# A change to a kernel

A Trainium2 kernel in raw Bass. Each change is traced through the code before it is run; then its result is given, and at the end why.

## The inputs

From the reference program:

~~~python
kernel_name = 'mk_seq_postln_d4_jaxref_r8_1915d8'
~~~

The reference program's inputs, by name, type and shape:

~~~text
L0_attn_x: float32 [2, 1024, 128]
L0_attn_Wq: float32 [128, 128]
L0_attn_bq: float32 [128]
L0_attn_Wk: float32 [128, 128]
L0_attn_bk: float32 [128]
L0_attn_Wv: float32 [128, 128]
L0_attn_bv: float32 [128]
L0_attn_Wo: float32 [128, 128]
L0_attn_bo: float32 [128]
L0_ffn_W_exp: float32 [128, 512]
L0_ffn_b_exp: float32 [512]
L0_ffn_up_weights: float32 [9, 256, 2, 2]
L0_ffn_up_bias: float32 [512]
L0_ffn_down_weights: float32 [9, 256, 2, 2]
L0_ffn_W_con: float32 [512, 128]
L0_ffn_b_con: float32 [128]
L0_ffn_down_bias: float32 [128]
L1_attn_qkv_w: float32 [3072, 128]
L1_attn_out_w: float32 [128, 1024]
L1_attn_bias_p: float32 [16, 1, 1]
L1_attn_bias_a: float32 [16, 1, 1]
L1_attn_rope_freqs: float32 [32]
L1_ffn_wqkv: float32 [2, 128, 1536]
L1_ffn_q_scale: float32 [2, 64]
L1_ffn_k_scale: float32 [2, 64]
L1_ffn_wo: float32 [2, 512, 128]
L1_ffn_ln_g: float32 [2, 128]
L1_ffn_ln_b: float32 [2, 128]
L1_ffn_w1: float32 [2, 128, 682]
L1_ffn_b1: float32 [2, 682]
L1_ffn_w2: float32 [2, 341, 128]
L1_ffn_b2: float32 [2, 128]
L2_attn_Wq: float32 [128, 128]
L2_attn_Wk: float32 [128, 128]
L2_attn_Wv: float32 [128, 128]
L2_attn_Wo: float32 [128, 128]
L2_attn_bo: float32 [128]
L2_attn_denom_bias: float32 [1, 16, 1, 1]
L2_ffn_w_in: float32 [512, 128]
L2_ffn_w_out: float32 [128, 256]
L2_ffn_w1: float32 [512, 128]
L2_ffn_w2: float32 [8, 128, 256]
L2_ffn_wg: float32 [2, 128]
L2_ffn_we: float32 [8, 128]
L2_ffn_gb: float32 [2]
L2_ffn_eb: float32 [8]
L3_attn_Wq: float32 [128, 128]
L3_attn_Wk: float32 [128, 128]
L3_attn_Wv: float32 [128, 128]
L3_attn_Wo: float32 [128, 128]
L3_attn_bo: float32 [128]
L3_ffn_w_router: float32 [8, 128]
L3_ffn_W1: float32 [8, 512, 128]
L3_ffn_b1: float32 [8, 512]
L3_ffn_W2: float32 [8, 128, 512]
L3_ffn_b2: float32 [8, 128]
L3_ffn_Ws1: float32 [512, 128]
L3_ffn_bs1: float32 [512]
L3_ffn_Ws2: float32 [128, 512]
L3_ffn_bs2: float32 [128]
~~~

## The kernel

This version passes the check below. Parts that the changes do not touch are left out, as marked.

~~~python
from contextlib import ExitStack
import numpy as np
import concourse.bass as bass
from concourse import mybir
F32 = mybir.dt.float32
BF16 = mybir.dt.bfloat16
ALU = mybir.AluOpType
ACT = mybir.ActivationFunctionType
AX = mybir.AxisListType
ds = bass.ds
P = 128
B, L, C = 2, 1024, 128
TPB = L // P
# ... lines 14 to 21 left out
    def __init__(self, sem, per, step=1):
        self.sem, self.per, self.step = sem, per, step
# ... lines 24 to 29 left out
class Chain:
    def __init__(self, eng, events, it=0):
        self.eng, self.events, self.it, self.n = eng, events, it, 0
    def done(self, ins):
        ins.then_inc(self.events.sem, 1)
        self.n += 1
        return ins
    def wait(self):
        self.eng.wait_ge(self.events.sem, self.events.at(self.it, self.n - 1))
    def step(self, ins):
        self.done(ins)
        self.wait()
# ... lines 42 to 46 left out
class Count:
# ... lines 48 to 51 left out
    def done(self, ins):
        ins.then_inc(self.sem, 1)
        self.n += 1
        return ins
    def wait(self):
        self.eng.wait_ge(self.sem, self.n)
    def step(self, ins):
        self.done(ins)
        self.wait()
# ... lines 61 to 108 left out
class Norm:
# ... lines 110 to 127 left out
    def vector(self, dve, chain, it, e, slot, tile0, y, scale=None, normed=True, also=None, more=None,
               y_full=None, y_free=None, wait_y=True):
# ... lines 130 to 139 left out
    def vector_stats(self, dve, chain, it, e, slot, tile0, y, scale=None, normed=True, also=None, more=None,
                     y_full=None, y_free=None, wait_y=True):
# ... lines 142 to 168 left out
    def vector_scale(self, dve, chain, it, e, slot, tile0, normed=True):
# ... lines 170 to 179 left out
        for i in range(GROUP):
            ins = nc.vector.tensor_scalar(k.xn[:, slot, i * C:(i + 1) * C], res[:, i * C:(i + 1) * C],
                                          k.mv[:, slot, i, 0:1], k.rstd[:, slot, 2, i:i + 1],
                                          ALU.subtract, ALU.mult)
            if i < GROUP - 1:
                chain.done(ins)
        ins.then_inc(self.xn_ready.sem, 1)
# ... lines 187 to 251 left out
        own = sem("_own_dve")
# ... lines 253 to 316 left out
        own = k.sem(name + "_own_dve", ctx)
# ... lines 318 to 345 left out
        own = sem("_own_dve")
# ... lines 347 to 433 left out
def l0_attention(k, mats):
    nc, d = k.nc, k.dram
    with ExitStack() as ctx:
# ... lines 437 to 455 left out
        with ExitStack() as c2:
# ... lines 457 to 493 left out
            def _(act):
                for n, (kind, i) in enumerate(jobs[:QK_JOBS]):
                    bank = k.ps_out[n % 2]
                    act.wait_ge(proj_full, n + 1)
                    if kind == "q":
                        ins = nc.scalar.activation(qT[:, i * 512:(i + 1) * 512], bank[:, :], ACT.Identity,
                                                   bias=bqk[:, 0:1])
                    elif kind == "k":
                        w = min(512, B * XB - i * 512)
                        ins = nc.scalar.activation(kT[:, i * 512:i * 512 + w], bank[:, 0:w], ACT.Identity,
                                                   bias=bqk[:, 1:2])
                    ins.then_inc(proj_taken, 1)
                act.wait_ge(proj_taken, QK_JOBS)
            @block.vector
            def _(dve):
                dve.wait_ge(proj_taken, QK_JOBS)
                for n, (kind, i) in list(enumerate(jobs))[QK_JOBS:]:
                    dve.wait_ge(proj_full, n + 1)
                    v = v_own if kind == "v" else v_dil
                    nc.vector.tensor_tensor(v[:, GROUP * i:GROUP * (i + 1), :],
                                            k.ps_out[n % 2][:, :].rearrange("p (t c) -> p t c", c=C),
                                            bv[:, :].unsqueeze(1).broadcast_to([P, GROUP, C]), ALU.add
                                            ).then_inc(proj_taken, 1)
                dve.wait_ge(proj_taken, len(jobs))
        with ExitStack() as c2:
            sm = lambda n: k.sem("l0a_" + n, c2)
            U, HEADS_A_TURN, RING, LAG = 8, 2, 4, 3
            PER_HEAD = U // HEADS_A_TURN
            TURNS = L0_HEADS // HEADS_A_TURN
            s_full = [Signal(sm(f"scores_full{i}"), U // 2) for i in range(2)]
            s_free = [Signal(sm(f"scores_free{i}"), U // 2) for i in range(2)]
# ... lines 525 to 562 left out
            def wide(v, s, shape, a, b):
                return v[:, s, :, a:b].unsqueeze(3).broadcast_to(shape)
# ... lines 565 to 568 left out
            def _(pool):
                for s in (q_ready, e_full, hc):
                    s.start(pool)
                def mask(t, j, wait=True):
# ... lines 573 to 576 left out
                    for b in range(B):
                        if wait:
                            pool.wait_ge(s_full[1].sem, s_full[1].at(t, (PER_HEAD * j + 2 * b + 1) // 2 - U // 2))
                        nc.gpsimd.tensor_tensor(qm[:, j, b * L:(b + 1) * L], qT[:, b * L:(b + 1) * L],
                                                hcol[:, j:j + 1].broadcast_to([P, L]), ALU.mult
# ... lines 582 to 610 left out
            def _(pe):
                for s in (*s_full, *t_full, o_full):
                    s.start(pe)
                def body(t, plan):
                    for what, u, back in plan:
                        it, j, uu = t - back, u // PER_HEAD, u % PER_HEAD
                        if what == "S":
                            slot, b = u % 2, uu // 2
                            pe.wait_ge(s_free[slot].sem, s_free[slot].at(it, u // 2 - 1))
                            if uu % 2 == 0:
                                pe.wait_ge(q_ready.sem, q_ready.at(it, B * j + b))
                            for i in range(4):
                                tile = (4 * uu + i) % TPB
                                qs = qm[:, j, b * L + tile * P:b * L + (tile + 1) * P]
                                c0 = b * XB + tile * P
                                pe.matmul(k.ps_scores[slot][:, i * 256:i * 256 + P], qs,
                                          kT[:, c0 + PAD:c0 + PAD + P], start=True, stop=True)
                                mm = pe.matmul(k.ps_scores[slot][:, i * 256 + P:(i + 1) * 256], qs,
                                               kT[:, c0:c0 + (P - 1) * DIL + 1:DIL], start=True, stop=True)
                            mm.then_inc(s_full[slot].sem, 1)
# ... lines 631 to 649 left out
            def _(dve):
                for s in (*s_free, shifted, inv_ready, maxed, subbed, added):
                    s.start(dve)
                def body(t, plan):
                    for what, u, back in plan:
                        it, s = t - back, u % 2
                        eo, ed = groups(probs, u % RING)
                        if what == "S":
                            scores, sd = groups(k.ps_scores[s], s)
                            dve.wait_ge(s_full[s].sem, s_full[s].at(it, u // 2))
# ... lines 660 to 669 left out
                            dve.sem_inc(s_free[s].sem, 1)
# ... lines 671 to 704 left out
def turn(pe, k, probs, t_full, t_done, it, u, blocks=8, event=every):
# ... lines 706 to 712 left out
def take_turned(eng, k, probsT, t_full, t_done, it, u, half, blocks=8, event=every):
# ... lines 714 to 716 left out
    ins = eng.copy(out, src) if eng is k.nc.scalar else eng.tensor_copy(out, src)
    ins.then_inc(t_done[half].sem, 1)
# ... lines 719 to 766 left out
        own = Signal(sem("_own_dve"), HALVES * Norm.DVE_STEPS)
# ... lines 768 to 832 left out
def l1_attention(k):
    nc, d = k.nc, k.dram
    LEAD, QT = 6, TPB
    U = 2 * QT
    RING, T_LAG, V_LAG = 4, 2, 3
    PIECES = 8
    PIECE = TABLE // (PIECES // 2)
    with ExitStack() as ctx:
        sb = lambda n, s: k.sb("l1_" + n, s, ctx=ctx)
        y = sb("y", [P, TILES * C])
        with ExitStack() as c2:
# ... lines 844 to 863 left out
            with ExitStack() as c3:
# ... lines 865 to 884 left out
                def _(dve):
                    c = Count(dve, own)
                    v_ = nc.vector
                    dve.wait_ge(loaded, 32)
                    dve.wait_ge(made, 2)
                    c.done(v_.tensor_scalar(ap[:, :], ap[:, :], 0.01, None, ALU.max))
                    c.done(v_.tensor_copy(dist[:, :], ints[:, :]))
                    c.step(v_.tensor_copy(turns, posi[:, :]))
                    c.step(v_.tensor_scalar(ang, turns, freq[:, 0:1], None, ALU.mult))
                    c.step(v_.tensor_scalar(turns, ang, 1 / TWO_PI, ROUND, ALU.mult, ALU.add))
                    c.step(v_.tensor_scalar(turns, turns, ROUND, None, ALU.subtract))
                    for part in (PI_A, PI_B, PI_C):
                        c.step(v_.scalar_tensor_tensor(ang, turns, -part, ang, ALU.mult, ALU.add))
                    c.step(v_.tensor_scalar(ang, ang, 3.1415925, -3.1415925, ALU.min, ALU.max))
                    dve.wait_ge(roots, 4)
                    c.done(v_.tensor_scalar(rope[:, 3, :], rope[:, 1, :], freq[:, 1:2], None, ALU.mult))
                    c.done(v_.tensor_scalar(rope[:, 2, :], rope[:, 0, :], 1.0, None, ALU.mult))
                    c.step(v_.tensor_scalar(rope[:, 0, :], rope[:, 0, :], -0.125, None, ALU.mult))
                    c.step(v_.tensor_scalar(rope[:, 1, :], rope[:, 1, :], freq[:, 1:2], -0.125, ALU.mult, ALU.mult))
# ... lines 904 to 913 left out
            with ExitStack() as c3:
# ... lines 915 to 917 left out
                s_full = [Signal(sm(f"scores_full{j}"), QT) for j in range(2)]
                s_free = [Signal(sm(f"scores_taken{j}"), QT) for j in range(2)]
# ... lines 920 to 928 left out
                v_ready = Signal(sm("v_ready"), 2)
# ... lines 930 to 979 left out
                def lead_vector(dve, it, b, x, slot, free):
                    dve.wait_ge(qk_ready.sem, qk_ready.at(it, x - 2))
                    kind, half = x // 2, slice((x % 2) * 512, (x % 2 + 1) * 512)
# ... lines 983 to 994 left out
                def lead_scalar(act, it, b, x, slot, free):
                    nc.scalar.copy(v[:, b, (x - 4) * GROUP:(x - 3) * GROUP, :],
                                   slot[:, 0:512].rearrange("p (t c) -> p t c", c=P)).then_inc(v_ready.sem, 1)
                    act.wait_ge(v_ready.sem, v_ready.at(it, x - 4))
                    act.sem_inc(free, 1)
                def lead_pool(pool, it, b, x):
                    pool.wait_ge(prod.sem, prod.at(it, x))
                    pool.wait_ge(crossed[x % 2].sem, crossed[x % 2].at(it, 4 * (x // 2) + 3))
                    half = slice((x % 2) * 512, (x % 2 + 1) * 512)
# ... lines 1004 to 1020 left out
                with nc.Block() as block:
# ... lines 1022 to 1051 left out
                    def _(act):
                        for s in (logs, v_ready, bias_ready):
# ... lines 1054 to 1078 left out
                def _(pool):
                    p_full.start(pool)
                    def body(hp, odd, b, plan):
# ... lines 1082 to 1086 left out
                        for n, own, t, job, v_ in plan:
                            if own:
                                for j in range(2):
# ... lines 1090 to 1092 left out
                                    nc.gpsimd.tensor_tensor(p, p, rinv[:, u:u + 1].broadcast_to([P, L]), ALU.mult
# ... lines 1094 to 1098 left out
                def _(pe):
                    for s in (*s_full, lead_full, t_full, o_full, y_full):
                        s.start(pe)
                    def body(hp, odd, b, plan):
                        now = turn_of(hp, b)
                        lead = any(job and job[0] == "P" for _, _, _, job, _ in plan)
                        def scores(n):
# ... lines 1106 to 1112 left out
                            for j in range(2):
                                pe.wait_ge(s_free[j].sem, s_free[j].at(now, n - 1))
                            for i in range(2):
                                for j in range(2):
                                    rows = slice(j * L1_D, (j + 1) * L1_D)
# ... lines 1118 to 1120 left out
                                    if i == 1:
                                        mm.then_inc(s_full[j].sem, 1)
# ... lines 1123 to 1135 left out
                        def values(n, back):
# ... lines 1137 to 1139 left out
                            if n == 0:
                                pe.wait_ge(v_ready.sem, v_ready.at(it, 1))
# ... lines 1142 to 1152 left out
                        for n, own, t, job, v_ in plan:
# ... lines 1154 to 1157 left out
                            if job and own:
                                pe.wait_ge(s_free[0].sem, s_free[0].at(now, n))
# ... lines 1160 to 1173 left out
                            if v_:
                                values(*v_)
                    turns(pe, body)
                @block.vector
                def _(dve):
                    for s in (*s_free, lead_free, t_dve, inv_ready, y_free):
                        s.start(dve)
                    def body(hp, odd, b, plan):
# ... lines 1182 to 1185 left out
                        for n, own, t, job, v_ in plan:
                            if own:
                                c0 = L - P - n * P
                                for j in range(2):
                                    u = 2 * n + j
                                    dve.wait_ge(s_full[j].sem, s_full[j].at(now, n))
# ... lines 1192 to 1195 left out
                                    nc.vector.tensor_tensor_reduce(
                                        probs[:, n % RING, j, :], slots[j][:, :], nbias[:, odd, j, c0:c0 + L], 1.0,
                                        HUGE, ALU.add, ALU.min, nmax[:, u:u + 1]).then_inc(s_free[j].sem, 1)
# ... lines 1199 to 1221 left out
                def _(act):
# ... lines 1223 to 1225 left out
                    def body(hp, odd, b, plan):
# ... lines 1227 to 1233 left out
                        def exponent(n, j):
                            u = 2 * n + j
                            act.wait_ge(s_free[j].sem, s_free[j].at(now, n))
# ... lines 1237 to 1239 left out
                        for n, own, t, job, v_ in plan:
# ... lines 1241 to 1282 left out
def l1_local_attention(k, layer):
# ... lines 1284 to 1286 left out
    R_LAG, LAG, RING = 2, 3, 4
    with ExitStack() as ctx:
        oT = k.sb(name + "_oT", [P, PAIRS_, B * L], ctx=ctx)
        with ExitStack() as c2:
# ... lines 1291 to 1316 left out
            v_ready = Signal(sm("v_ready"), 2 * T)
# ... lines 1318 to 1326 left out
            s_full = Signal(sm("scores_full"), T)
            s_free = Signal(sm("scores_taken"), T)
# ... lines 1329 to 1341 left out
            def swapped(out, src, table):
                hf = F1_D // 2
                for lo, hi in ((0, hf), (hf, 0)):
                    yield (heads(out)[:, :, :, lo:lo + hf], heads(src)[:, :, :, hi:hi + hf],
                           table[:, :, lo:lo + hf].unsqueeze(2).broadcast_to([P, 2, F1_HEADS, hf]))
# ... lines 1347 to 1353 left out
            def _(pool):
# ... lines 1355 to 1360 left out
                with pool.Fori(0, B) as b:
                    for t in range(T):
# ... lines 1363 to 1366 left out
                        for a in range(2):
                            ins = nc.gpsimd.tensor_tensor(
                                heads(t1[:, s, :])[:, a, :, :], heads(qkn[:, s, :])[:, a, :, :],
                                tab[:, 0, t, a, :].unsqueeze(1).broadcast_to([P, F1_HEADS, F1_D]), ALU.mult)
                        ins.then_inc(first.sem, 1)
# ... lines 1372 to 1375 left out
                    for t in range(T):
                        pool.wait_ge(inv_ready.sem, inv_ready.at(b, t))
                        p3 = probs[:, t % RING, :].rearrange("p (h q) -> p h q", q=P)
                        nc.gpsimd.tensor_tensor(p3, p3, rinv[:, t, :].unsqueeze(2).broadcast_to([P, F1_HEADS, P]),
                                                ALU.mult).then_inc(p_full.sem, 1)
            @block.tensor
            def _(pe):
                for s in (qk_full, v_full, r_full, s_full, *t_full, o_full):
# ... lines 1384 to 1386 left out
                with pe.Fori(0, B) as b:
                    for t in range(T + R_LAG):
                        if t < T:
                            if t % (T // 2) == 0:
                                pe.wait_ge(h_ready.sem, h_ready.at(b, t // (T // 2)))
                            f = qk_free if t >= 2 else s_free
# ... lines 1393 to 1398 left out
                            for i, h in enumerate((before, own)):
                                f, e = (v_ready, 2 * t - 2 + i) if t else (o_free, i - 2)
# ... lines 1401 to 1416 left out
                    for what, t in plan:
                        if what == "S":
                            f, e = (s_free, t - 2) if t >= 2 else (qk_free, T - 2 + t)
# ... lines 1420 to 1428 left out
                            mm.then_inc(s_full.sem, 1)
# ... lines 1430 to 1435 left out
                        else:
                            for half in range(2):
                                pe.wait_ge(t_done[half].sem, t_done[half].at(b, t))
                            if t < 2:
                                pe.wait_ge(v_ready.sem, v_ready.at(b, 2 * T - 1))
# ... lines 1441 to 1454 left out
            def _(dve):
                for s in (summed, inverse, qk_free, second, s_free, max_ready, inv_ready, t_done[1], o_free):
                    s.start(dve)
                dve.wait_ge(w_loaded, 64)
                for a in range(2):
                    for qk in range(2):
                        nc.vector.tensor_tensor(tab[:, a, :, qk, :], tab[:, a, :, qk, :],
                                                scales[:, a, qk, :].unsqueeze(1).broadcast_to([P, T, F1_D]),
                                                ALU.mult).then_inc(tab_ready, 1)
                dve.wait_ge(tab_ready, 4)
                with dve.Fori(0, B) as b:
                    own = Chain(dve, inverse, b)
                    for t in range(T):
# ... lines 1468 to 1472 left out
                        if t < T:
# ... lines 1474 to 1478 left out
                            nc.vector.tensor_tensor(
                                qkn[:, s, :].rearrange("p (h e) -> p h e", e=F1_D),
                                k.ps_scores[s][:, :].rearrange("p (h e) -> p h e", e=F1_D),
                                rn[:, s, 1, :].unsqueeze(2).broadcast_to([P, 16, F1_D]), ALU.mult
# ... lines 1483 to 1485 left out
                            for out, src, table in swapped(sq[:, u % 2, :], qkn[:, u % 2, :], tab[:, 1, u, :, :]):
                                for a in range(2):
                                    ins = nc.vector.tensor_tensor(out[:, a], src[:, a], table[:, a], ALU.mult)
                            ins.then_inc(second.sem, 1)
                    dve.wait_ge(roped.sem, roped.at(b, T - 1))
                    for what, t in plan:
                        if what == "S":
                            dve.wait_ge(s_full.sem, s_full.at(b, t))
# ... lines 1494 to 1496 left out
                            nc.vector.tensor_tensor(
                                p3, k.ps_scores[t % 2][:, :].rearrange("p (h q) -> p h q", q=P),
                                mask[:, min(t, 1):min(t, 1) + 1, :].broadcast_to([P, F1_HEADS, P]), ALU.add
                                ).then_inc(s_free.sem, 1)
                            dve.wait_ge(s_free.sem, s_free.at(b, t))
# ... lines 1502 to 1515 left out
            def _(act):
                for s in (h_ready, squared, rooted, r_done, v_ready, e_full, t_done[0]):
                    s.start(act)
                with act.Fori(0, B) as b:
# ... lines 1520 to 1522 left out
                    for half in range(2):
                        c0, c1 = edges[half:half + 2]
                        for lo in (0, 64):
                            at = b * XB + (PAD - WINDOW - lo // 64 + c0)
                            ins = nc.scalar.activation(hs[lo:lo + 64, c0:c1], k.xT[lo:lo + 64, ds(at, c1 - c0)],
                                                       ACT.Copy)
                        ins.then_inc(h_ready.sem, 1)
                    for t in range(T + R_LAG):
                        if t < T:
# ... lines 1532 to 1536 left out
                            for i in range(2):
                                act.wait_ge(v_full.sem, v_full.at(b, 2 * t + i))
                                nc.scalar.copy(v[:, i, t, :], k.ps_out[i][:, :]).then_inc(v_ready.sem, 1)
# ... lines 1540 to 1543 left out
                        if t >= R_LAG:
                            r = t - R_LAG
                            act.wait_ge(r_full.sem, r_full.at(b, 2 * r))
                            for j in range(2):
                                rows = slice(j * F1_D, (j + 1) * F1_D)
                                ins = nc.scalar.copy(qT[rows, j, :, r * P:(r + 1) * P],
                                                     k.ps_turned[0][rows, :].rearrange("p (c q) -> p c q", q=P))
                            ins.then_inc(r_done.sem, 1)
# ... lines 1552 to 1555 left out
                    for what, t in plan:
                        if what == "S":
                            act.wait_ge(max_ready.sem, max_ready.at(b, t))
                            for h in range(F1_HEADS):
                                p1 = probs[:, t % RING, h * P:(h + 1) * P]
                                ins = nc.scalar.activation(p1, p1, ACT.Exp, bias=nmax[:, t % 2, h:h + 1],
                                                           accum_out=rsum[:, t, h:h + 1])
                            ins.then_inc(e_full.sem, 1)
# ... lines 1564 to 1568 left out
def l1_geglu(k, layer, x_in):
# ... lines 1570 to 1573 left out
    with ExitStack() as ctx:
# ... lines 1575 to 1603 left out
        own = Signal(sem("_own_dve"), HALVES * ((Norm.DVE_STEPS + 1 if last else 1) + 12))
# ... lines 1605 to 1696 left out
        def _(dve):
# ... lines 1698 to 1702 left out
            with dve.Fori(0, B) as b:
# ... lines 1704 to 1714 left out
                for g in range(HALVES):
                    dve.wait_ge(root.sem, root.at(b, g))
                    chain.step(nc.vector.reciprocal(rs[:, g, 2, :], rs[:, g, 1, :]))
                    for i in range(GROUP):
                        ins = nc.vector.tensor_scalar(hn[:, g, i * C:(i + 1) * C],
                                                      k.ps_turned[g][:, i * P:(i + 1) * P], mv[:, g, i, 0:1],
                                                      rs[:, g, 2, i:i + 1], ALU.subtract, ALU.mult)
                        if i < GROUP - 1:
                            chain.done(ins)
                    ins.then_inc(hn_ready.sem, 1)
# ... lines 1725 to 1737 left out
def small_head_attention(k, name, inputs, causal, denom, wo_dram, bo_dram, more_loads):
    nc, d = k.nc, k.dram
    H, D, PARTS = 16, 8, 3
    PAIRS_ALL = B * H // 2
    SETS = PAIRS_ALL // 2
    STEPS = 2 * TPB
    LEADS = 6 if causal else 5
    ROWS, MAX_ROW = PARTS * PARTS * D, 96
    R_ROWS = MAX_ROW + PARTS * TPB
    BUFS, RING = 3, 3
# ... lines 1748 to 1754 left out
    TURN_AT = {0: STEPS - 6, 1: 2}
    SET_AT = v_slot(TPB - 1) - STEPS + 4
    TURNS = PAIRS_ALL + 2
    first_query = (lambda kb: kb * P) if causal else (lambda kb: 0)
    seen = (lambda qt: (qt + 1) * P) if causal else (lambda qt: L)
    s_on = lambda t: t < PAIRS_ALL
    r_on = lambda t: 1 <= t <= PAIRS_ALL
    r_index = lambda t, n: (t - 1) * STEPS + n
    slot_of = lambda p, n: (p * STEPS + n) % SLOTS
    def values_at(t, n):
        out = []
        for back in (1, 2):
            p, kb = t - back, (n + (back - 1) * STEPS - v_slot(0)) // 2
            if 0 <= p < PAIRS_ALL and 0 <= kb < TPB and v_slot(kb) == n + (back - 1) * STEPS:
# ... lines 1769 to 1775 left out
    for t in range(TURNS):
        for n in range(STEPS):
            if s_on(t):
# ... lines 1779 to 1781 left out
            if s_on(t):
# ... lines 1783 to 1788 left out
    q_parts = nc.dram_tensor(f"{name}_parts_q", (PARTS, B * P, L), BF16, kind="Internal").ap()
    k_parts = nc.dram_tensor(f"{name}_parts_k", (B * P * PARTS, L), BF16, kind="Internal").ap()
    with ExitStack() as ctx:
# ... lines 1792 to 1794 left out
        with ExitStack() as c2:
# ... lines 1796 to 1798 left out
            tile_rows = sb("_tile_rows", [P, TPB])
            v = sb("_v", [P, B * C, TPB])
            acc = sb("_acc", [P, 2, 512])
            qs = sb("_q_rows", [P, BUFS, 2, L], BF16)
            ks = sb("_k_rows", [P, BUFS, 2, L], BF16)
            fill = sb("_fill", [P, L], BF16)
            vz = sb("_v_pair", [P, 2, 2, TPB, 32])
            rest = sb("_rest", [P, 2, 512])
            parts = sb("_parts", [P, 2, PARTS, B * L], BF16)
            pT = sb("_probs_T", [P, SLOTS, L])
            low = sb("_lowest", [P, 2, 4, TPB])
            low_b = sb("_low_bf16", [P, 2, 2, TPB], BF16)
            low_p = sb("_low_parts", [P, 2, 32])
            low_t = sb("_low_turned", [P, 2, 32])
            den = sb("_den", [P, 2, 32])
            if causal:
                eye, tri = sb("_eye", [P, P], BF16), sb("_tri", [P, P], BF16)
            sm = lambda n: k.sem(name + "_" + n, c2)
            loaded, consts, filled, made, moved = sm("w_loaded"), sm("consts"), sm("filled"), sm("made"), [
                sm(f"parts_moved{b}") for b in range(B)]
# ... lines 1819 to 1825 stand in the diff
                "x_biased", "extra_ready", "second_unset", "min_done"))
            block = c2.enter_context(nc.Block())
            ring = [k.ps_ring[:, i * 512:(i + 1) * 512] for i in range(RING)]
            r_slot, acc_bank = k.ps_scores, k.ps_out[0]
            p_bank = [k.ps_scores[i // 2][:, (i % 2) * 512:(i % 2 + 1) * 512] for i in range(4)]
            jobs = [(kind, i) for i in range(NG) for kind in range(2)] + [(2, i) for i in range(NG)]
            SPLIT = 2 * NG
            q_scale = -float(D ** -0.5)
            CONSTS = 4 if denom is not None else 3
            @block.sync
            def _(sp):
                def load(p):
                    i = p % BUFS
                    for j in range(2):
                        if p >= BUFS:
                            sp.wait_ge(r_full, r_index(p - BUFS + 1, step_of[j, TPB - 1]) + 1)
                        if p == PAIRS_ALL // 2:
                            sp.wait_ge(moved[1], 16 * (1 + PARTS))
                        r0 = p * (2 * D) + j * D
                        done = rows_ready[i][j]
                        sp.dma_start(ks[0:ROWS, i, j, :], k_parts[PARTS * r0:PARTS * (r0 + D), :].unsqueeze(0)
                                     .broadcast_to([PARTS, PARTS * D, L])).then_inc(done, 16)
                        for m in range(PARTS):
                            sp.dma_start(qs[m * PARTS * D:(m + 1) * PARTS * D, i, j, :],
                                         q_parts[m, r0:r0 + D, :].unsqueeze(0).broadcast_to([PARTS, D, L])
                                         ).then_inc(done, 16)
                def store(b):
                    tokens = slice(b * L, (b + 1) * L)
# ... lines 1854 to 1856 left out
                    k_batch = k_parts[b * P * PARTS:(b + 1) * P * PARTS, :].rearrange("(h s d) t -> s h d t", s=PARTS, d=D)
                    for i in range(PARTS):
                        sp.dma_start(k_batch[i], parts[:, 1, i, tokens]).then_inc(moved[b], 16)
                sp.dma_start(w[:, :], d[inputs]).then_inc(loaded, 16)
                sp.dma_start(tile_rows[:, :], d["tile_rows"]).then_inc(consts, 16)
                sp.dma_start(wo[:, :], d[wo_dram].rearrange("p o c -> p (o c)")).then_inc(consts, 16)
                sp.dma_start(bo[:, 0, :], d[bo_dram].rearrange("o c -> (o c)").partition_broadcast(P)).then_inc(consts, 16)
                if denom is not None:
                    sp.dma_start(extra[:, :], d[denom].partition_broadcast(P)).then_inc(consts, 16)
                sp.wait_ge(made, 2)
                for i in range(BUFS):
                    for j in range(2):
                        sp.dma_start(qs[ROWS:MAX_ROW, i, j, :], fill[ROWS:MAX_ROW, :]).then_inc(filled, 16)
                        sp.dma_start(ks[ROWS:R_ROWS, i, j, :], fill[ROWS:R_ROWS, :]).then_inc(filled, 16)
                store(0)
                sp.wait_ge(moved[0], 16 * (1 + PARTS))
# ... lines 1873 to 1877 left out
                for p in range(BUFS, PAIRS_ALL):
                    load(p)
            @block.gpsimd
            def _(pool):
# ... lines 1882 to 1885 left out
                g.memset(fill[MAX_ROW:P, :], -1.0).then_inc(made, 1)
# ... lines 1887 to 1889 left out
                own.done(g.memset(low_p[:, :, :], 0.0))
                for j in range(2):
                    g.memset(low[:, j, 1, :], HUGE).then_inc(unset, 1)
                if causal:
# ... lines 1894 to 1898 left out
                if causal:
# ... lines 1900 to 1905 left out
                    g.memset(extra[:, :], 1e-8).then_inc(extra_ready, 1)
                pool.wait_ge(consts, 16 * CONSTS)
                for i in range(NG):
                    x = k.x_tok[:, i * 512:(i + 1) * 512].rearrange("p (t c) -> p t c", c=C)
                    g.tensor_tensor(x, x, bo[:, :, :].broadcast_to([P, GROUP, C]), ALU.add).then_inc(x_biased, 1)
                def split(p, j):
                    pool.wait_ge(min_done, 2 * p + j + 1)
                    lo, lb, lp = low[:, j, :, :], low_b[:, j, :, :], low_p[:, j, :]
                    if p >= 1:
                        pool.wait_ge(max_rows, 2 * (p - 1) + j + 1)
                    own.done(g.memset(lo[:, 1, :], HUGE))
                    own.step(g.tensor_tensor(lb[:, 0, :], lo[:, 2, :], one, ALU.mult))
                    own.step(g.tensor_tensor(lp[:, 0:TPB], lb[:, 0, :], one, ALU.mult))
                    own.step(g.tensor_tensor(lo[:, 3, :], lo[:, 2, :], lp[:, 0:TPB], ALU.subtract))
                    own.step(g.tensor_tensor(lb[:, 1, :], lo[:, 3, :], one, ALU.mult))
# ... lines 1921 to 1926 stand in the diff
                    if p >= 2:
                        pool.wait_ge(v_done, (p - 1) * TPB)
                    for j in range(2):
                        at = p * (2 * D) + j * D
                        ins = g.tensor_copy(vz[:, c, j, :, 16 * c:16 * c + D].rearrange("p t d -> p d t"),
                                            v[:, at:at + D, :])
# ... lines 1933 to 1938 stand in the diff
                            diag = pT[:, slot_of(t - 1, n), kb * P:(kb + 1) * P]
                            g.affine_select(out=diag, in_=diag, compare_op=ALU.is_ge, fill=0.0, base=0,
                                            pattern=[[1, P]], channel_multiplier=-1).then_inc(cut, 1)
                        if r_on(t) and n == 0:
                            split(t - 1, 1)
                            values(t - 1)
                        if s_on(t) and n == TPB:
                            split(t, 0)
            @block.tensor
            def _(pe):
                pe.wait_ge(loaded, 16)
                for n, (kind, i) in enumerate(jobs):
                    bank = p_bank[n % 4]
                    if n >= 4:
# ... lines 1953 to 1962 left out
                def ring_bank(key):
                    m = place[key]
                    if m >= RING:
                        pe.wait_ge(s_free, freed[at_place[m - RING]])
                    return ring[m % RING]
                def scores(p, n, part):
                    j, qt = n // TPB, n % TPB
                    i, half = p % BUFS, seen(qt) // 2
                    if qt == 0 and part == 0:
                        pe.wait_ge(rows_ready[i][j], 64 * (p // BUFS + 1))
                    bank = ring_bank((("first", "second")[part], p, n))
                    last = seen(qt) - P
                    mm = pe.matmul(bank[:, 0:half], qs[0:ROWS, i, j, qt * P:(qt + 1) * P],
                                   ks[0:ROWS, i, j, part * half:(part + 1) * half], start=True, stop=not causal,
                                   skip_group_check=True)
                    if causal and (part + 1) * half > last:
# ... lines 1979 to 1982 left out
                    if part == 1:
                        mm.then_inc(s_full, 1)
                def shifted_scores(p, n, t):
                    j, kb = steps[n]
                    i = p % BUFS
                    m = r_index(t, n)
                    if kb == 0:
                        pe.wait_ge(max_rows, 2 * p + j + 1)
                    if m == 0:
                        pe.wait_ge(v_copied, NG)
                        pe.wait_ge(filled, 16 * 4 * BUFS)
                    if m >= 2:
                        pe.wait_ge(e_full, m - 1)
                    for half in range(2):
                        c0 = max(first_query(kb), half * 512)
                        if c0 < (half + 1) * 512:
                            mm = pe.matmul(r_slot[m % 2][:, c0:(half + 1) * 512],
                                           ks[0:R_ROWS, i, j, kb * P:(kb + 1) * P],
                                           qs[0:R_ROWS, i, j, c0:(half + 1) * 512], start=True, stop=True)
                    mm.then_inc(r_full, 1)
                def values(p, kb):
                    c = p % 2
                    if kb == 0:
                        pe.wait_ge(v_ready, p + 1)
                        if c == 0 and p >= 2:
                            pe.wait_ge(acc_taken, p // 2)
                    pe.wait_ge(cut if causal else e_full, p * STEPS + step_of[1, kb] + 1)
# ... lines 2010 to 2025 left out
                if causal:
                    pe.wait_ge(made, 3)
                for t in range(TURNS):
                    for n in range(STEPS):
                        if s_on(t):
                            scores(t, n, 0)
                        if r_on(t):
# ... lines 2033 to 2037 left out
                        if s_on(t):
                            scores(t, n, 1)
            @block.vector
            def _(dve):
                v_ = nc.vector
                own = Count(dve, own_dve)
                for n in range(SPLIT + 1):
                    if n < SPLIT:
                        kind, i = jobs[n]
                        c = slice(i * 512, (i + 1) * 512)
# ... lines 2048 to 2050 left out
                        v_.scalar_tensor_tensor(rest[:, n % 2, :], p_bank[n % 4], q_scale if kind == 0 else 1.0,
                                                parts[:, kind, 0, c], ALU.mult, ALU.subtract).then_inc(p_rest, 1)
                    if n >= 1:
                        kind, i = jobs[n - 1]
                        c = slice(i * 512, (i + 1) * 512)
                        dve.wait_ge(p_mid, n)
                        v_.tensor_tensor(parts[:, kind, 2, c], rest[:, (n - 1) % 2, :], parts[:, kind, 1, c],
                                         ALU.subtract).then_inc(p_low, 1)
                def lowest(p, n):
                    j, qt = n // TPB, n % TPB
                    half = seen(qt) // 2
                    a, b = (place[part, p, n] % RING for part in ("first", "second"))
                    dve.wait_ge(s_full, p * STEPS + n + 1)
                    if qt == 0 and p == 0:
                        dve.wait_ge(unset, j + 1)
                    if qt == 0 and p >= 1:
                        dve.wait_ge(low_ready, 2 * (p - 1) + j + 1)
                    if b - a == 1:
                        both = k.ps_ring[:, a * 512:(b + 1) * 512].rearrange("p (r c) -> p r c", r=2)[:, :, 0:half]
                        v_.tensor_reduce(low[:, j, 0, qt:qt + 1], both, AX.XY, ALU.min).then_inc(s_free, 2)
                    else:
                        for m in range(2):
                            v_.tensor_reduce(low[:, j, m, qt:qt + 1], ring[(a, b)[m]][:, 0:half], AX.X, ALU.min
                                             ).then_inc(s_free, 1)
                    if qt == TPB - 1:
# ... lines 2076 to 2094 stand in the diff
                        dve.wait_ge(extra_ready, 1)
                    bank = ring[place["set", s] % RING][:, :].rearrange(
                        "p (b j half c e) -> p b j half c e", b=GROUP, j=2, half=2, c=2)
                    h0, b_ = (s % 4) * 4, s // 4
                    dn = den[:, 0, :].rearrange("p (b j half c) -> p b j half c", j=2, half=2, c=2)
                    rc = den[:, 1, :].rearrange("p (b j half c) -> p b j half c", j=2, half=2, c=2)
                    for j in range(2):
                        for c in range(2):
                            h = h0 + 2 * c + j
                            own.done(v_.tensor_scalar(dn[:, :, j, :, c], bank[:, :, j, :, c, D], extra[:, h:h + 1], None,
                                                      ALU.add))
                    own.wait()
                    own.step(v_.reciprocal(den[:, 1, :], den[:, 0, :]))
                    for j in range(2):
                        for c in range(2):
                            h = h0 + 2 * c + j
                            ins = v_.tensor_tensor(
                                o_tok[:, b_ * TPB:(b_ + 1) * TPB, h * D:(h + 1) * D].rearrange(
                                    "p (half b) d -> p b half d", half=2),
                                bank[:, :, j, :, c, 0:D],
                                rc[:, :, j, :, c].unsqueeze(3).broadcast_to([P, GROUP, 2, D]), ALU.mult)
                    ins.then_inc(s_free, 1)
                for t in range(TURNS):
                    for n in range(STEPS):
                        if s_on(t):
                            lowest(t, n)
# ... lines 2121 to 2129 stand in the diff
                    if n < SPLIT:
                        kind, i = jobs[n]
                        c = slice(i * 512, (i + 1) * 512)
                        act.wait_ge(p_full, n + 1)
                        nc.scalar.activation(parts[:, kind, 0, c], p_bank[n % 4], ACT.Copy,
                                             scale=q_scale if kind == 0 else 1.0).then_inc(p_high, 1)
                    if n >= 1:
                        kind, i = jobs[n - 1]
                        c = slice(i * 512, (i + 1) * 512)
                        act.wait_ge(p_rest, n)
                        nc.scalar.activation(parts[:, kind, 1, c], rest[:, (n - 1) % 2, :], ACT.Copy).then_inc(p_mid, 1)
                for n in range(SPLIT, len(jobs)):
                    b, t0 = jobs[n][1] // 2, (jobs[n][1] % 2) * GROUP
                    act.wait_ge(p_full, n + 1)
                    nc.scalar.copy(v[:, b * C:(b + 1) * C, t0:t0 + GROUP],
                                   p_bank[n % 4].rearrange("p (t c) -> p c t", c=C)).then_inc(v_copied, 1)
                if denom is not None:
                    act.wait_ge(consts, 16 * CONSTS)
                    nc.scalar.activation(extra[:, :], extra[:, :], ACT.Exp).then_inc(extra_ready, 1)
                for t in range(TURNS):
                    for n in range(STEPS):
                        if r_on(t):
# ... lines 2152 to 2168 left out
        o_turned, o_taken, own = sem("_o_turned"), sem("_o_taken"), sem("_own_dve")
# ... lines 2170 to 2223 left out
def softmax_rows(dve, own, probs, scores, tmp, passes, acts, n):
# ... lines 2225 to 2227 left out
    v.tensor_tensor(probs, scores, tmp.unsqueeze(2).broadcast_to([P, T, E]), ALU.subtract).then_inc(passes, 1)
# ... lines 2229 to 2231 left out
    own.step(v.tensor_tensor(probs, probs, tmp.unsqueeze(2).broadcast_to([P, T, E]), ALU.mult))
def top_two(dve, own, gates, probs, rank, tmp, hit, scale):
    v = dve
    T, E = probs.shape[1], probs.shape[2]
    wide = tmp.unsqueeze(2).broadcast_to([P, T, E])
# ... lines 2237 to 2248 left out
def route(k, name, w_dram, b_dram, rank, gates, scale, groups):
    nc, d = k.nc, k.dram
    n_in = EXPERTS + groups
    with ExitStack() as ctx:
# ... lines 2253 to 2290 left out
        def _(dve):
# ... lines 2292 to 2296 left out
            if groups:
# ... lines 2298 to 2303 left out
                for g in range(groups):
                    e = lg[:, :, groups + g * per:groups + (g + 1) * per]
                    own.done(v.tensor_tensor(e, e, sel[:, :, g].unsqueeze(2).broadcast_to([P, TILES, per]), ALU.add))
                own.wait()
            softmax_rows(v, own, probs[:, :, :], lg[:, :, groups:n_in], tmp[:, :], passes, acts, 2 if groups else 1)
            if groups:
                own.step(v.tensor_tensor(probs[:, :, :], probs[:, :, :],
                                         best[:, :].unsqueeze(2).broadcast_to([P, TILES, EXPERTS]), ALU.mult))
# ... lines 2312 to 2324 left out
def l2_ffn(k, w):
# ... lines 2326 to 2328 left out
    with ExitStack() as ctx:
# ... lines 2330 to 2345 left out
        own = Signal(sem("_own_dve"), HALVES * (Norm.DVE_STEPS + 2 * GROUP))
# ... lines 2347 to 2406 left out
        def _(dve):
# ... lines 2408 to 2410 left out
            with dve.Fori(0, B) as b:
# ... lines 2412 to 2418 left out
                for g in range(HALVES):
                    tile0 = b * TPB + g * GROUP
                    def routed(res):
                        for i in range(GROUP):
# ... lines 2423 to 2426 left out
                            nc.vector.tensor_tensor(
                                prod[:, s, :, :], k.ps_scores[s][:, :].rearrange("p (e c) -> p e c", c=C),
                                gate.unsqueeze(2).broadcast_to([P, EXPERTS, C]), ALU.mult).then_inc(r_free[s].sem, 1)
# ... lines 2430 to 2454 left out
def l3_ffn(k, w):
    nc, d = k.nc, k.dram
    CH, HALVES, E = F3_HID // P, NG // B, EXPERTS + 1
    with ExitStack() as ctx:
# ... lines 2459 to 2471 left out
        own = Signal(sem("_own_dve"), HALVES * (Norm.DVE_STEPS + 2 * EXPERTS))
# ... lines 2473 to 2535 left out
        def _(dve):
# ... lines 2537 to 2540 left out
            with dve.Fori(0, B) as b:
                chain = Chain(dve, own, b)
                for g in range(HALVES):
                    tile0 = b * TPB + g * GROUP
                    def experts(res):
                        for e in range(1, E):
# ... lines 2547 to 2549 left out
                            gate = gates[:, ds(tile0, GROUP), e - 1:e].broadcast_to([P, GROUP, C])
                            y = scaled[:, s, :].rearrange("p (t c) -> p t c", c=C)
                            nc.vector.tensor_tensor(
                                y, k.ps_out[s][:, :].rearrange("p (t c) -> p t c", c=C),
                                b2r[:, e - 1:e, :].broadcast_to([P, GROUP, C]), ALU.add).then_inc(e_free[s].sem, 1)
# ... lines 2555 to 2561 left out
def layouts(inputs):
# ... lines 2563 to 2570 left out
    for j in range(TPB):
        for half in range(2):
            rows = slice(64 * half, 64 * half + 64)
# ... lines 2574 to 2594 left out
    base = (half + f32(0.4 * F1_D)) / f32(1.4 * F1_D)
    scale = base[None, :] ** ((t - L // 2) / f32(WINDOW // 2))[:, None]
    cos, sin = np.cos(fr.astype(np.float64)).astype(f32), np.sin(fr.astype(np.float64)).astype(f32)
    two = lambda x, y: np.concatenate([x, y], 1)
# ... lines 2599 to 2603 left out
        both = np.stack([a["L1_ffn_q_scale"][layer], a["L1_ffn_k_scale"][layer]])
# ... lines 2605 to 2622 left out
    seen = (j >= i) & (j <= i + WINDOW)
    seen = np.stack([seen & ((p[:, None] >= WINDOW) | (j >= WINDOW)), seen], 1)
    out["F1_mask"] = np.where(seen, 0.0, -HUGE).astype(f32)
    out["tile_rows"] = (p[:, None] % 32 % TPB == np.arange(TPB)[None, :]).astype(f32)
    out["rank"] = np.broadcast_to(np.arange(EXPERTS, 0, -1, dtype=f32), (P, TILES, EXPERTS))
# ... lines 2628 to 2667 left out
~~~

## The check

Each version is built for the chip and then run in the instruction-level simulator with its race detector on. The run must end, and the outputs must be finite and agree with the reference within bounds. A version can fail by a data race, a semaphore race, a deadlock, NaN or inf, wrong values, a read of memory that it has not written, or a refusal by the build. The simulator fills memory that was never written with NaN and refuses most reads of bytes that still belong to an earlier tile.

## Change 1, to the kernel above

~~~diff
--- before.py
+++ after.py
@@ -1819,7 +1819,8 @@
             rows_ready = [[sm(f"rows_ready{i}{j}") for j in range(2)] for i in range(BUFS)]
             p_full, p_high, p_rest, p_mid, p_low, v_copied = (sm(n) for n in (
                 "proj_full", "part_high", "part_rest", "part_mid", "part_low", "v_copied"))
-            s_full, s_free, low_ready, max_rows = sm("scores_full"), sm("scores_taken"), sm("low_ready"), sm("max_rows")
+            s_full, s_free, low_ready, low_turned, max_rows = (sm(n) for n in (
+                "scores_full", "scores_taken", "low_ready", "low_turned", "max_rows"))
             r_full, e_full, cut, v_ready, v_done = sm("r_full"), sm("exp_done"), sm("cut"), sm("v_ready"), sm("v_done")
             acc_taken, set_full, own_dve, own_pool = sm("acc_taken"), sm("set_full"), sm("own_dve"), sm("own_pool")
             x_biased, extra_ready, unset, min_done = (sm(n) for n in (
@@ -1921,6 +1922,23 @@
                     own.step(g.tensor_tensor(lp[:, TPB:2 * TPB], lb[:, 1, :], one, ALU.mult))
                     g.tensor_tensor(lp[:, 2 * TPB:3 * TPB], lo[:, 3, :], lp[:, TPB:2 * TPB], ALU.subtract
                                     ).then_inc(low_ready, 1)
+                def max_to_rows(p, j, cuts):
+                    i = p % BUFS
+                    pool.wait_ge(low_turned, 2 * p + j + 1)
+                    if cuts:
+                        pool.wait_ge(cut, cuts)
+                    if p >= 1 or j == 1:
+                        pool.wait_ge(v_ready, p + j)
+                    for b in range(P // 32):
+                        r = slice(32 * b, 32 * b + PARTS * TPB)
+                        ins = g.tensor_tensor(
+                            qs[MAX_ROW:R_ROWS, i, j, :].rearrange("r (t b q) -> r b t q", b=P // 32, q=32)[:, b, :, :],
+                            low_t[r, j, :].unsqueeze(1).broadcast_to([PARTS * TPB, TPB, 32]),
+                            tile_rows[r, :].unsqueeze(2).broadcast_to([PARTS * TPB, TPB, 32]), ALU.mult)
+                        if b < P // 32 - 1:
+                            own.step(ins)
+                    ins.then_inc(max_rows, 1)
+                    pool.wait_ge(max_rows, 2 * p + j + 1)
                 def values(p):
                     c = p % 2
                     pool.wait_ge(v_copied, NG)
@@ -1933,6 +1951,10 @@
                     ins.then_inc(v_ready, 1)
                 for t in range(TURNS):
                     for n in range(STEPS):
+                        if s_on(t) and n == TURN_AT[0] + 1:
+                            max_to_rows(t, 0, max(0, t - 1) * STEPS + n if causal and t else 0)
+                        if r_on(t) and n == TURN_AT[1] + 1:
+                            max_to_rows(t - 1, 1, (t - 1) * STEPS + n if causal else 0)
                         if r_on(t) and causal:
                             kb = steps[n][1]
                             pool.wait_ge(e_full, r_index(t, n) + 1)
@@ -2076,19 +2098,9 @@
                         dve.wait_ge(s_free, freed["second", p, n])
                         v_.tensor_tensor(low[:, j, 2, :], low[:, j, 0, :], low[:, j, 1, :], ALU.min
                                          ).then_inc(min_done, 1)
-                def max_to_rows(p, j):
-                    i = p % BUFS
+                def turn_lowest(p, j):
                     dve.wait_ge(low_ready, 2 * p + j + 1)
-                    own.step(v_.transpose(low_t[:, j, :], low_p[:, j, :]))
-                    if p == 0 and j == 0:
-                        dve.wait_ge(consts, 16 * CONSTS)
-                    for b in range(P // 32):
-                        r = slice(32 * b, 32 * b + PARTS * TPB)
-                        ins = v_.tensor_tensor(
-                            qs[MAX_ROW:R_ROWS, i, j, :].rearrange("r (t b q) -> r b t q", b=P // 32, q=32)[:, b, :, :],
-                            low_t[r, j, :].unsqueeze(1).broadcast_to([PARTS * TPB, TPB, 32]),
-                            tile_rows[r, :].unsqueeze(2).broadcast_to([PARTS * TPB, TPB, 32]), ALU.mult)
-                    ins.then_inc(max_rows, 1)
+                    v_.transpose(low_t[:, j, :], low_p[:, j, :]).then_inc(low_turned, 1)
                 def take_set(s):
                     dve.wait_ge(set_full, s + 1)
                     if s == 0:
@@ -2121,9 +2133,9 @@
                         if set_at(t, n) is not None:
                             take_set(set_at(t, n))
                         if s_on(t) and n == TURN_AT[0]:
-                            max_to_rows(t, 0)
+                            turn_lowest(t, 0)
                         if r_on(t) and n == TURN_AT[1]:
-                            max_to_rows(t - 1, 1)
+                            turn_lowest(t - 1, 1)
             @block.scalar
             def _(act):
                 for n in range(SPLIT + 1):
~~~

### Trace

**1. Hunks in order.**
- Hunk 1: adds semaphore `low_turned` beside `s_full, s_free, low_ready, max_rows`.
- Hunk 2: adds `max_to_rows(p, j, cuts)` on Pool. It reads `low_t` and `tile_rows`, writes `qs[96:120, i, j, :]`, and uses `low_turned`, `cut`, `v_ready`, `own`, `max_rows`.
- Hunk 3: calls it on Pool at n = `TURN_AT[0] + 1` = 11 and n = `TURN_AT[1] + 1` = 3, before that step's cut.
- Hunk 4: on DVE, keeps only the `low_ready` wait and the transpose, now with `then_inc(low_turned, 1)`. The multiplies, the `own.step` and the `consts` wait go.
- Hunk 5: renames the two DVE calls.

**2. Shapes and legality.** ROWS = 72, MAX_ROW = 96, R_ROWS = 120. The output slice is [24, 8, 32] bf16 in SBUF at partition 96. The inputs are `low_t[r, j, :]` (24x32, broadcast over 8) and `tile_rows[r, :]` (24x8, broadcast over 32), both starting at 32b. All operands are SBUF, so the ban on PSUM for GpSimd is not touched. Both inputs share a start partition. For b = 0, 1, 2 the output starts at another quadrant than the inputs. Is that legal on Pool? The Trainium skill's GPSIMD Engine Reference speaks of each core working on its native 16 partitions, and states no rule against an output with a different start. The old lines did this shift on DVE. This remains an open risk, not a fault shown by code. The values are bf16-exact parts times 0 or 1, so the engine change does not alter them.

**3. Who writes `tile_rows` before Pool reads it?** DVE's `dve.wait_ge(consts, 16 * CONSTS)` is gone. Pool has `pool.wait_ge(consts, 16 * CONSTS)` before its turn loop, which covers every call. Did another DVE read rely on the lost wait? `take_set` reads `extra` after `extra_ready`. In the `denom` form ScalarE increments that after its own `consts` wait; in the other form Pool's memset does. No exposed reader is printed.

**4. Low-turned counts.** DVE order: (0,0) at turn 0 n=10, (0,1) at turn 1 n=2, (1,0) at turn 1 n=10, and finally (15,1) at turn 16 n=2. The counts become 1, 2, 3 ... 32. Pool waits for 2p+j+1: 1, 2, 3 ... 32 in the same order. One engine increments, one transpose per count. These agree.

**5. `v_ready` and `cut` waits on Pool.** `values(t - 1)` runs at turn t, n=0, and gives count t.
- `max_to_rows(t, 0)` for t >= 1 waits for t: met.
- `max_to_rows(t - 1, 1)` waits for (t-1)+1 = t: met by the n=0 call of the same turn.

The cut of step n is number (t-1)*16+n+1, which matches PE's `p * STEPS + step_of[1, kb] + 1`. Before step n exactly (t-1)*16+n have been issued.
- Turn 1, n=11: asks for 0+11, steps 0..10.
- Turn 1, n=3: asks for 3.
- Turn 8, n=11: asks for 123 = 7*16+11.
- Turn 16, n=3: asks for 243 = 15*16+3.

At turn 0 the argument is 0 and the wait is skipped. No wait exceeds what Pool has issued already.

**6. `own` and `max_rows`.** `own.step(ins)` for b = 0..2 increments and waits with a count that includes all earlier `own` events. The fourth multiply increments `max_rows` and is waited for. Does one completion cover four writes? The first three have been waited for on `own`, so PE's wait for 2p+j+1 implies all four. This also deals with the skill's warning that consecutive Pool instructions do not order the Q7 cores.

**7. Reuse of `low_t`.** Can the transpose for (p, j) overwrite what Pool still reads for (p-1, j)? DVE waits for `low_ready` 2p+j+1, which comes from `split(p, j)`. For j=0, p=1: Pool's `max_to_rows(0, 0)` is at turn 0 n=11 and ends with its wait; `split(1, 0)` is at turn 1 n=8. For j=1: the earlier call is at turn 1 n=3, and `split(1, 1)` at turn 2 n=0. In addition `split` waits for `max_rows` 2(p-1)+j+1. That closes the write after read.

**8. Reuse of `low_p` and the removed own.step.** `split(p, j)` rewrites `low_p` after `max_rows` for p-1, which now follows `low_turned`, hence the transpose's completion. The removed `own.step` ordered the transpose against the DVE multiplies; these now sit on Pool behind `low_turned`. No DVE instruction reads `low_t` any more.

**9. Reuse of `qs[96:120]`.** The previous readers are `shifted_scores(p - 3)` on PE, in turn p-2. Pool reaches (p, j) behind `low_turned`, then DVE's `low_ready`, then `min_done`, then `s_full` for pair p, which PE signals after those matmuls. Matmuls complete in program order. The DMA loads write rows 0:72 and the fills 72:96 of `qs`, so they are disjoint.

**10. Deadlock at n=11?** Pool holds cut 11 until DVE has passed n=10. DVE needs `s_full` up to step 10 and `low_ready` from Pool's n=8, already issued. PE through step 10 may wait in `values` for cuts, but a cut of step 11 needs the exp of PE's step 11 shifted scores, so nothing in step 10 can depend on it. Cuts 0..10 precede the Pool block. `take_set` placement is partly left out; its wait order on DVE is unchanged.

**11. Deadlock at n=3?** Pool waits for DVE's n=2 transpose, behind `lowest(t, 2)`, needing PE's `scores(t, 2, 1)`. PE waits for `max_rows` 2(t-1)+2 at `steps` entry (1, 0). The order of `steps` is left out. The old DVE producer stood behind `lowest(t, 2)` too, so that entry could not lie at step 2 or earlier without hanging already. With it at step 3 or later, Pool needs only exps of steps 0..2, which PE has fed. No cycle. At turn 16 there is no `lowest`, so DVE arrives at once.

**12. Pool's own waits on `max_rows`.** Pool now waits for a semaphore it feeds itself. `split(t, 0)` at n=8 asks for 2(t-1)+1, given at turn t-1 n=11. `split(t - 1, 1)` at n=0 asks for 2(t-2)+2, given at turn t-1 n=3. Both lie earlier in Pool's program.

**13. Weighing.** Counts, reuse and cycles close on printed lines. The riskiest new access is Pool's read of `low_t` against DVE's next transpose, closed by `pool.wait_ge(max_rows, 2 * p + j + 1)` ahead of the next `split`. The residue is the partition shift on Pool and the left-out `steps` order. The forecast is a pass.

Verdict before the run: it passes the check (chance of passing: 83 in 100).

### Result

The version passed the check. It also gave the right result on a Trainium2 chip.

## Why change 1 passed

A near version failed with a data race:

~~~text
RaceCondition: Serialization hazard (Pool instruction with Q7 core 6 writing SBUF partitions 96-111 then Pool instruction with Q7 core 0 writing SBUF partitions 96-111): the earlier instruction is Pool instruction #894 and engine Pool is only synchronized with Pool instructions through #890 when the current instruction issues; two Q7 cores both reading, or both writing, the same 16 SBUF partitions at the same time can corrupt data and hang the Pool engine (seen on trn2 hardware). Make the Pool engine wait for the earlier instruction's completion before it issues the current one.
Earlier instruction:
[cut]
~~~

From that version to this one:

~~~diff
--- before.py
+++ after.py
@@ -1923,7 +1923,11 @@
                     g.tensor_tensor(lp[:, 2 * TPB:3 * TPB], lo[:, 3, :], lp[:, TPB:2 * TPB], ALU.subtract
                                     ).then_inc(low_ready, 1)
-                def max_to_rows(p, j):
+                def max_to_rows(p, j, cuts):
                     i = p % BUFS
                     pool.wait_ge(low_turned, 2 * p + j + 1)
+                    if cuts:
+                        pool.wait_ge(cut, cuts)
+                    if p >= 1 or j == 1:
+                        pool.wait_ge(v_ready, p + j)
                     for b in range(P // 32):
                         r = slice(32 * b, 32 * b + PARTS * TPB)
@@ -1935,4 +1939,5 @@
                             own.step(ins)
                     ins.then_inc(max_rows, 1)
+                    pool.wait_ge(max_rows, 2 * p + j + 1)
                 def values(p):
                     c = p % 2
@@ -1948,7 +1953,7 @@
                     for n in range(STEPS):
                         if s_on(t) and n == TURN_AT[0] + 1:
-                            max_to_rows(t, 0)
+                            max_to_rows(t, 0, max(0, t - 1) * STEPS + n if causal and t else 0)
                         if r_on(t) and n == TURN_AT[1] + 1:
-                            max_to_rows(t - 1, 1)
+                            max_to_rows(t - 1, 1, (t - 1) * STEPS + n if causal else 0)
                         if r_on(t) and causal:
                             kb = steps[n][1]
~~~

The easiest break is the Pool multiply into `qs[MAX_ROW:R_ROWS, i, j, :]`. Its output starts at partition 96. Pool counts its Q7 cores from an operand's start, so core 0 writes 96-111 here. In an instruction starting at partition 0, such as the `affine_select` on `pT` or the copy into `vz`, core 6 owns 96-111. Two cores both reading, or both writing, the same 16 partitions need a completion wait between them. That rule comes from the message; the GPSIMD page adds that consecutive Pool instructions are no barrier.

In front stand `pool.wait_ge(cut, cuts)`, covering each earlier cut, and `pool.wait_ge(v_ready, p + j)`, covering the `vz` copies. The last `split` instruction is covered through `low_ready` and `low_turned`. Behind stands `pool.wait_ge(max_rows, 2 * p + j + 1)`, before the next start-0 instruction.

The near version lacked those three waits. Its message names core 6, then core 0, on 96-111, with Pool synchronized only through #890, so #894 had not been waited for. That is the front side; #894 is likely a `vz` copy or a cut. A version without only the trailing wait was not run. Before the change these multiplies ran on DVE, so no Q7 core was involved.

The trace in hindsight. The outcome was right, but the risk that decides the case was never closed. Step 2 came near and left the partition shift as "an open risk"; step 5 counted the `cut` and `v_ready` waits only for deadlock.
- Step 6, "This also deals with the skill's warning": waiting on the four multiplies orders them and what follows; the preceding start-0 instructions need the `cut` and `v_ready` waits.
- Step 11, "DVE arrives at once": at turn 16 `turn_lowest` still waits for `low_ready` 32, from `split(15, 1)` at n=0.
- Step 13, "The riskiest new access is Pool's read of `low_t`": it is the write to partitions 96-119.

Step 11 rested partly on the left-out order of `steps`, and step 10 on the partly left-out placement of `take_set`. The pass and the chip result settle the partition shift and the deadlock doubts.

To carry over. When work moves to Pool with an operand starting at a partition other than 0, map its Q7 cores from that start and check for a Pool completion wait or an explicit drain both before and after it, against Pool instructions that put another core on the same 16 partitions, both reading or both writing.
